# A change to a kernel

A Trainium2 kernel in raw Bass. Each change is traced through the code before it is run; then its result is given, and at the end why.

## The inputs

From the reference program:

~~~python
kernel_name = 'mk_perceiver_d1_seqx_r2_d4f21a'
~~~

The reference program's inputs, by name, type and shape:

~~~text
x: float32 [1, 512, 512]
ctx_768: float32 [1, 8192, 384]
L0_xattn_Wq: float32 [512, 512]
L0_xattn_bq: float32 [512]
L0_xattn_Wk: float32 [384, 512]
L0_xattn_bk: float32 [512]
L0_xattn_Wv: float32 [384, 512]
L0_xattn_bv: float32 [512]
L0_xattn_Wo: float32 [512, 512]
L0_xattn_bo: float32 [512]
L0_attn_Wq: float32 [512, 512]
L0_attn_Wk: float32 [512, 512]
L0_attn_Wv: float32 [512, 512]
L0_attn_Wo: float32 [512, 512]
L0_ffn_gate_w: float32 [512, 8]
L0_ffn_gate_b: float32 [8]
L0_ffn_w1: float32 [8, 512, 2048]
L0_ffn_b1: float32 [8, 2048]
L0_ffn_w2: float32 [8, 2048, 512]
L0_ffn_b2: float32 [8, 512]
~~~

## The kernel

This version passes the check below. Parts that the changes do not touch are left out, as marked.

~~~python
import numpy as np
import concourse.bass as bass
from concourse import mybir
from contextlib import ExitStack
F32 = mybir.dt.float32
F32R = mybir.dt.float32r
I32 = mybir.dt.int32
ALU = mybir.AluOpType
ACT = mybir.ActivationFunctionType
AX = mybir.AxisListType
P = 128
T, C, CK = 512, 512, 384
N = 8192
H, D = 16, 32
NT = T // P
NC = C // P
NK = CK // P
G, HG = NC, P // D
EPS = 1e-5
E, HID = 8, 2048
KB = 512
NB = N // KB
CB = KB // P
U = G * CB
RING = 8
WARM = 34
SP = 3
def bank(ps, i, n=512):
    return ps[:, i * 512:i * 512 + n]
# ... lines 30 to 33 left out
class LayerNorm:
    def __init__(self, s, ctx, name="ln"):
        nc = s.nc
        self.ps, self.eps, self.ident = s.ps, s.eps, s.ident
        self.stats, self.mv, self.std, self.rstd = \
            [ctx.enter_context(nc.sbuf_tensor(name + "_" + n, shape, F32))
             for n, shape in (("stats", [P, NT, 6]), ("mv", [P, NT, 2]), ("std", [P, NT]), ("rstd", [P, NT]))]
        (self.stats_done, self.mv_done, self.std_done, self.rstd_done, self.xn_done, self.turned, self.dve_kept,
         self.act_kept) = \
            [ctx.enter_context(nc.semaphore(name + "_" + n))
             for n in ("stats_done", "mv_done", "std_done", "rstd_done", "xn_done", "turned", "dve_kept", "act_kept")]
    def vector_moments(self, dve, before, src, tile=None):
# ... lines 46 to 54 left out
    def vector_normalise(self, dve, before, src, dst):
# ... lines 56 to 58 left out
        for t in range(NT):
            dve.tensor_scalar(dst[:, t, :], src[:, t, :], self.mv[:, t, 0:1], self.rstd[:, t:t + 1],
                              ALU.subtract, ALU.mult).then_inc(self.xn_done, 1)
# ... lines 62 to 73 left out
    def scalar_keep(self, act, before, dst):
        for k in range(1, NC, 2):
            act.wait_ge(self.turned, before * NC + k + 1)
            act.copy(dst[:, k, :], bank(self.ps, k)).then_inc(self.act_kept, 1)
    def wait_kept(self, eng, before):
        eng.wait_ge(self.dve_kept, (before + 1) * NC // 2)
        eng.wait_ge(self.act_kept, (before + 1) * NC // 2)
def cross_attention(s, d, wide, oacc, x1):
    nc, ps = s.nc, s.ps
    outer = ExitStack()
    with outer:
        def sb(ctx, name, shape, dt=F32):
            return ctx.enter_context(nc.sbuf_tensor(name, shape, dt))
        def sem(ctx, name):
            return ctx.enter_context(nc.semaphore(name))
        qs = wide[:, :, :].rearrange("p (j g) t -> p j g t", j=HG)
        qf = x1
        wk = [sb(outer, f"wk_{x}", [P, NK, C], F32R) for x in "hl"]
        wv = [sb(outer, f"wv_{x}", [P, NK, C], F32R) for x in "hl"]
# ... lines 93 to 95 left out
        with ExitStack() as ctx:
            ks = sb(ctx, "k_stack", [P, 2, HG, KB], F32R)
            khl = sb(ctx, "k_split", [P, 2, KB], F32R)
            early = sb(ctx, "early", [P, 2])
            vb = sb(ctx, "v", [P, CB, G, P])
            ch = [sb(ctx, f"ctx_h{i}", [P, NK, KB], F32R) for i in range(2)]
            cl_at = next_place(nc)
            cl = [sb(ctx, f"ctx_l{i}", [P, NK, KB], F32R) for i in range(2)]
            pr_at = next_place(nc)
            pr = [sb(ctx, f"probs{i}", [P, HG, T]) for i in range(RING - 1)] + [x1]
            names = ("ctx_loaded", "ch_done", "cl_done", "v_made", "k_made", "v_kept", "kh_kept", "kl_kept",
                     "sa_ready", "sb_ready", "ea_done", "eb_done", "pv_done", "o_kept", "den_added")
            (ctx_loaded, ch_done, cl_done, v_made, k_made, v_kept, kh_kept, kl_kept,
             sa_ready, sb_ready, ea_done, eb_done, pv_done, o_kept, den_added) = \
                [sem(ctx, n) for n in names]
            k_stacked = [sem(ctx, f"k_stacked{g}") for g in range(G)]
            names = ("x_in", "ctx0_in", "wv_in", "wk_in", "wq_in_q_out", "small_in", "consts", "w_high", "w_low",
                     "q_done", "q_copied", "q_split", "q_stacked_pool", "q_stacked_first",
                     "q_stacked_second", "ident_in")
            (x_in, ctx0_in, wv_in, wk_in, wq_in_q_out, small_in, consts, w_high, w_low,
             q_done, q_copied, q_split, q_stacked_pool, q_stacked_first, q_stacked_second, ident_in) = \
                [sem(ctx, n) for n in names]
            size = 4 * G * T
            def at(name, shape, offset, dt=F32):
                return nc.alloc_sbuf_tensor_at(name, shape, dt, offset=offset)[:, :, :]
            x, xn = [at(n, [P, NT, C], s.wide_at + i * size) for i, n in enumerate(("x_in", "xn1"))]
            wq, xnT = [at(n, [P, NC, C], pr_at + (1 + i) * size) for i, n in enumerate(("wq", "xnT1"))]
            khl_second = at("k_split_second", [P, 2, KB], pr_at + 5 * size, F32R)
# ... lines 124 to 130 stand in the diff
                return bank(ps, j)
            with nc.Block() as block:
                def k_halves(m):
                    return khl_second if isinstance(m, int) and m == 1 else khl[:, :, :]
                def v_bank(m):
                    return bank(ps, 6 if isinstance(m, int) and m < 2 else 7)
                def v_place(par, c, g):
                    return vb[:, c, g, :] if par == 0 else vb[:, g, c, :]
                def ctx_low(pool, b, par, k):
# ... lines 140 to 145 stand in the diff
                        for half in range(2):
                            src = (qh, ql)[half][g // 2][D * j:D * j + D, g % 2:g % 2 + n, :].bitcast(F32)
                            eng.dma_start(qs[64 * half:64 * half + 64, j, g:g + n, :].bitcast(F32)
                                          .rearrange("p g t -> p (g t)"),
                                          src.rearrange("p g t -> p (g t)").unsqueeze(1).broadcast_to([D, 2, n * T]))\
# ... lines 151 to 165 stand in the diff
                        sp.dma_start(craw[par], src).then_inc(ctx_loaded, 16)
                    rows = "(k p) n -> p k n"
                    sp.dma_start(x, d["x"].rearrange("(t p) c -> p t c", p=P)).then_inc(x_in, 16)
                    sp.dma_start(s.ident[:, :], d["ident"]).then_inc(ident_in, 16)
                    sp.dma_start(craw[0], ctxT[:, :, 0:KB]).then_inc(ctx0_in, 16)
                    sp.dma_start(wk_raw, d["Wk"].rearrange(rows, p=P)).then_inc(wk_in, 16)
                    sp.dma_start(wq, d["Wq"].rearrange(rows, p=P)).then_inc(wq_in_q_out, 16)
# ... lines 173 to 193 stand in the diff
                    blocks(NB // 2 - 1, last=True)
                    sp.wait_ge(wq_in_q_out, 32)
                @block.gpsimd
                def _(pool):
                    pool.memset(s.eps[:, :], EPS).then_inc(consts, 1)
                    pool.memset(s.ones[:, :], 1.0).then_inc(consts, 1)
# ... lines 200 to 205 stand in the diff
                        ctx_low(pool, 1, 1, k)
                    def blocks(it, last=False):
                        for par in range(2):
                            b = it * 2 + par
                            if not last:
                                for k in range(NK):
# ... lines 212 to 215 left out
                    blocks(NB // 2 - 1, last=True)
                @block.tensor
                def _(pe):
                    def product(b, par, kind, g, lo, hi):
                        if lo == 0:
                            if g == 0 and kind == "v":
                                pe.wait_ge(cl_done, b * NK + NK)
                            m = b * G + g
                            if isinstance(m, int) and m < 2:
                                if m:
                                    pe.wait_ge(v_kept if kind == "v" else kl_kept, m)
                            elif kind == "v":
                                pe.wait_ge(kl_kept, m)
                            else:
                                pe.wait_ge(v_kept, m + 1)
                        for m in range(lo, hi):
                            k, which = m // 3, m % 3
                            c = (ch, ch, cl)[which][par]
                            w = (wv if kind == "v" else wk)[(0, 1, 0)[which]]
                            cols = slice(g * P, g * P + P)
                            if kind == "v":
                                last = pe.matmul(v_bank(b * G + g), c[:, k, cols], w[:, k, :],
                                                 start=(m == 0), stop=(m == 8))
                            else:
                                last = pe.matmul(bank(ps, 7), w[:, k, cols], c[:, k, :],
                                                 start=(m == 0), stop=(m == 8))
                        if hi == 9:
                            last.then_inc(v_made if kind == "v" else k_made, 1)
                    def scores(b, g, c, pair):
                        n, q = b * G + g, 2 * c + pair
                        if q >= SP:
                            done, i = ((ea_done, eb_done)[(q - SP) % 2], n * CB + (q - SP) // 2 + 1)
                        else:
                            done, i = (ea_done, eb_done, None)[q], n * CB
                        if done is not None and not (isinstance(i, int) and i == 0):
                            pe.wait_ge(done, i)
                        if q == 0:
                            pe.wait_ge(k_stacked[g], b * SD + SD)
                        for j in range(2):
                            last = pe.matmul(sbank(2 * (q % SP) + j), ks[:, g % 2, 2 * pair + j, c * P:c * P + P],
                                             qs[:, 2 * pair + j, g, :], start=True, stop=True)
                        last.then_inc((sa_ready, sb_ready)[pair], 1)
                    def weighted(par, g, c):
                        for j in range(HG):
                            last = pe.matmul(ps[D * j:D * j + D, 6 * 512:7 * 512],
                                             v_place(par, c, g)[:, D * j:D * j + D], pr[(g * CB + c) % RING][:, j, :],
                                             start=(c == 0), stop=(c == CB - 1), tile_position=(0, D * j))
                        last.then_inc(pv_done, 1)
                    def group_weighted(b, par, g):
                        if isinstance(b, int) and b * G + g == 0:
                            pe.wait_ge(v_kept, 2)
                        else:
                            pe.wait_ge(o_kept, b * G + g)
                        for c in range(CB):
                            if g == 0 and c > 1:
                                pe.wait_ge(v_kept, b * CB + c + 1)
                            weighted(par, g, c)
                    pe.wait_ge(consts, 2)
                    for _ in range(WARM):
# ... lines 275 to 283 stand in the diff
                        for k in range(NC):
# ... lines 285 to 296 stand in the diff
                    def blocks(it, first=False, last=False):
                        for par in range(2):
                            b = it * 2 + par
                            end = last and par == 1
                            for g in range(G):
                                if first and par == 0 and g == 1:
                                    pe.wait_ge(q_stacked_second, 2 * 16 * HG)
# ... lines 304 to 311 stand in the diff
                                    scores(b, g, q // 2, q % 2)
                                    if first and par == 0 and g == 0:
                                        first_products(q)
                                        continue
                                    for kind, cuts in (("v", v_cuts), ("k", k_cuts)):
                                        if cuts[q + 1] > cuts[q] and not (end and g > 1):
                                            product(nb, npar, kind, ng, cuts[q], cuts[q + 1])
                                if g > 0:
                                    group_weighted(b, par, g - 1)
                                elif not (first and par == 0):
                                    group_weighted(b - 1, 1 - par, G - 1)
                    blocks(0, first=True)
# ... lines 324 to 327 left out
                    for c in range(CB):
                        pe.wait_ge(eb_done, NB * U - CB + c + 1)
                        weighted(1, G - 1, c)
                @block.scalar
                def _(act):
                    def keep_v(b, par, g):
                        act.wait_ge(v_made, b * CB + g + 1)
                        if not (isinstance(b, int) and b == 0):
                            act.wait_ge(pv_done, b * U - U + (g + 1) * CB)
                        if par == 0:
                            act.copy(vb[:, g, :, :], v_bank(b * G + g)).then_inc(v_kept, 1)
                        else:
                            act.copy(vb[:, :, g, :], bank(ps, 7).rearrange("p (q n) -> p q n", n=P)).then_inc(v_kept, 1)
                    def keep_kh(b, g):
                        m = b * G + g
                        act.wait_ge(k_made, m + 1)
                        if not (isinstance(m, int) and m < 2):
                            act.wait_ge(k_stacked[(g + 3) % G], b * SD + (SD if g else 0))
                        act.activation(k_halves(m)[:, 0, :], bank(ps, 7), ACT.Identity,
                                       bias=s.bk[:, g:g + 1]).then_inc(kh_kept, 1)
                    def exps(b, i, pair):
                        n = b * U + i
                        act.wait_ge((sa_ready, sb_ready)[pair], n + 1)
                        if not (isinstance(n, int) and n < RING) and pair == 0:
                            act.wait_ge(pv_done, n - RING + 1)
                            act.wait_ge(den_added, n - RING + 1)
                        at = (2 * i + pair) % (2 * CB) % SP
                        act.activation(pr[i % RING][:, 2 * pair:2 * pair + 2, :], ps[:, at * 1024:at * 1024 + 1024],
                                       ACT.Exp).then_inc((ea_done, eb_done)[pair], 1)
                    def ctx_high(par, k):
                        act.copy(ch[par][:, k, :], craw[par][:, k, :]).then_inc(ch_done, 1)
                    act.wait_ge(consts, 1)
                    act.activation(early[:, 0:1], s.eps[:, :], ACT.Sqrt)
                    s.ln.scalar_roots(act, 0)
                    act.wait_ge(ctx0_in, 16)
                    for k in range(NK):
                        ctx_high(0, k)
# ... lines 365 to 378 stand in the diff
                            end = last and par == 1
                            for i in range(U):
                                g, c = i // CB, i % CB
# ... lines 382 to 401 stand in the diff
                                    keep_kh(b, g + 2)
                                elif not end:
                                    keep_kh(b + 1, g - 2)
                                if g == 2 and not last:
                                    act.wait_ge(ctx_loaded, b * 16 + 32)
# ... lines 407 to 411 left out
                    blocks(0, first=True)
# ... lines 413 to 416 left out
                def _(dve):
                    def keep_kl(b, g):
                        m = b * G + g
                        dve.wait_ge(kh_kept, m + 1)
                        dve.scalar_tensor_tensor(k_halves(m)[:, 1, :], bank(ps, 7), s.bk[:, g:g + 1],
                                                 k_halves(m)[:, 0, :].bitcast(F32), ALU.add,
                                                 ALU.subtract).then_inc(kl_kept, 1)
                    def keep_o(b, g):
                        dve.wait_ge(pv_done, b * U + g * CB + CB)
                        if isinstance(b, int) and b == 0:
# ... lines 427 to 430 left out
                                          ALU.add).then_inc(o_kept, 1)
                    dve.wait_ge(x_in, 16)
                    s.ln.vector_moments(dve, 0, x)
                    s.ln.vector_normalise(dve, 0, x, xn)
                    dve.wait_ge(w_high, 1)
# ... lines 436 to 445 stand in the diff
                                          ALU.add, ALU.mult).then_inc(q_copied, 1)
                        dve.wait_ge(q_copied, 2 * g + 1)
                        dve.tensor_copy(qh[g // 2][:, g % 2, :], qf[:, g, :]).then_inc(q_copied, 1)
# ... lines 449 to 454 stand in the diff
                            b = it * 2 + par
                            end = last and par == 1
                            for i in range(U):
                                g, c = i // CB, i % CB
                                n = b * U + i
                                dve.wait_ge(eb_done, n + 1)
                                if first and par == 0 and c == 0:
# ... lines 462 to 466 left out
                                if c == 0:
                                    if g >= 2:
                                        if first and par == 0 and g == 2:
                                            dve.wait_ge(q_stacked_pool, 2 * 16 * HG)
# ... lines 471 to 479 stand in the diff
                                        keep_kl(b + 1, g - 2)
                    blocks(0, first=True)
                    with dve.Fori(1, NB // 2 - 1) as it:
                        blocks(it)
# ... lines 484 to 495 left out
def general_keys_values(s, d, kT_d, v_d, even):
    nc, ps = s.nc, s.ps
    with ExitStack() as ctx:
        def sb(name, shape, dt=F32):
            return ctx.enter_context(nc.sbuf_tensor(name, shape, dt))
        def sem(name):
            return again(s, name)
        wk, wv = sb("g_wk", [P, NK, C]), sb("g_wv", [P, NK, C])
        cx = sb("g_ctx", [P, NK, KB])
        kb, vb = sb("g_k", [P, G, KB]), sb("g_v", [P, CB, C])
# ... lines 506 to 508 left out
        with nc.Block() as block:
            @block.sync
            def _(sp):
                sp.dma_start(wk[:, :, :], d["Wk"].rearrange("(k p) n -> p k n", p=P)).then_inc(stored, 16)
                sp.dma_start(wv[:, :, :], d["Wv"].rearrange("(k p) n -> p k n", p=P)).then_inc(stored, 16)
                with sp.Fori(0, NB) as b:
                    sp.dma_start(cx[:, :, :], ctxT[:, :, bass.ds(b * KB, KB)]).then_inc(c_in, 16)
                    sp.wait_ge(kv_kept, b * (G + CB) + G + CB)
                    sp.dma_start(kT_d.rearrange("(g p) n -> p g n", p=P)[:, :, bass.ds(b * KB, KB)], kb[:, :, :])\
                      .then_inc(stored, 16)
                    sp.dma_start(v_d.rearrange("(b c p) n -> b p c n", p=P, c=CB)[bass.ds(b, 1)].squeeze(0),
                                 vb[:, :, :]).then_inc(stored, 16)
                sp.wait_ge(stored, NB * 32 + 32)
            @block.tensor
            def _(pe):
                pe.wait_ge(stored, 32)
                with pe.Fori(0, NB) as b:
                    pe.wait_ge(c_in, b * 16 + 16)
                    for g in range(G):
                        for k in range(NK):
                            last = pe.matmul(bank(ps, g), wk[:, k, g * P:g * P + P], cx[:, k, :],
                                             start=(k == 0), stop=(k == NK - 1))
                        last.then_inc(k_made, 1)
                    for c in range(CB):
                        for k in range(NK):
                            last = pe.matmul(bank(ps, 4 + c), cx[:, k, c * P:c * P + P], wv[:, k, :],
                                             start=(k == 0), stop=(k == NK - 1))
# ... lines 536 to 548 left out
            def _(dve):
                with dve.Fori(0, NB) as b:
                    dve.wait_ge(stored, b * 32 + 32)
                    for c in range(CB):
                        dve.wait_ge(v_made, b * CB + c + 1)
                        dve.tensor_copy(vb[:, c, :], bank(ps, 4 + c)).then_inc(kv_kept, 1)
def general_heads(s, d, kT_d, v_d, even, oacc):
    nc, ps = s.nc, s.ps
# ... lines 557 to 559 left out
    with ExitStack() as ctx:
        def sb(name, shape, dt=F32):
            return ctx.enter_context(nc.sbuf_tensor(name, shape, dt))
        def sem(name):
            return again(s, name)
        q, k, v = sb("g_qh", [D, P]), sb("g_kh", [D, N]), sb("g_vh", [P, N // P, D])
        sc, eq, pT = sb("g_sc", [P, N]), sb("g_eq", [P, N]), sb("g_pT", [P, N // P, P])
        ot, mt = sb("g_ot", [D, P]), sb("g_mt", [D, P])
# ... lines 568 to 576 left out
        with nc.Block() as block:
            @block.sync
            def _(sp):
                with sp.Fori(0, H) as h:
                    with sp.Fori(0, NT) as t:
                        r = h * NT + t
                        sp.wait_ge(stored, r * 32 + 32)
                        sp.dma_start(q[:, :], d["qT_d"][bass.ds(h * D, D), bass.ds(t * P, P)]).then_inc(loaded, 16)
                        sp.dma_start(k[:, :], kT_d[bass.ds(h * D, D), :]).then_inc(loaded, 16)
                        sp.dma_start(v[:, :, :], v_d.rearrange("(c p) n -> p c n", p=P)[:, :, bass.ds(h * D, D)])\
                          .then_inc(loaded, 16)
                        sp.wait_ge(o_kept, r * 2 + 2)
                        sp.dma_start(o_d[bass.ds(h * D, D), bass.ds(t * P, P)], ot[:, :]).then_inc(stored, 16)
                        sp.dma_start(m_d[bass.ds(h * D, D), bass.ds(t * P, P)], mt[:, :]).then_inc(stored, 16)
# ... lines 591 to 594 left out
            def _(pe):
                with pe.Fori(0, H) as h:
                    with pe.Fori(0, NT) as t:
# ... lines 598 to 614 left out
                        for c in range(N // P):
                            last = pe.matmul(ps[0:D, 0:P], v[:, c, :], pT[:, c, :], start=(c == 0),
                                             stop=(c == N // P - 1))
                        last.then_inc(o_made, 1)
                        for c in range(N // P):
                            last = pe.matmul(ps[0:D, 512:512 + P], v[:, c, :], even[:, :], start=(c == 0),
# ... lines 621 to 636 left out
            def _(dve):
                dve.memset(flag[:, :], 1.0).then_inc(step, 1)
                with dve.Fori(0, H) as h:
                    with dve.Fori(0, NT) as t:
# ... lines 641 to 663 left out
                        dve.tensor_copy(ot[:, :], ps[0:D, 0:P]).then_inc(o_kept, 1)
                        dve.tensor_copy(mt[:, :], ps[0:D, 512:512 + P]).then_inc(o_kept, 1)
# ... lines 666 to 679 left out
def sums(act, s, layer, g, junk, den, rden, junk_free):
    at = (layer * G + g) * 3
    for i, src in enumerate((den, rden)):
        if 2 * g + i:
            act.wait_ge(junk_free, 2 * g + i)
        act.activation(junk[:, :], src, ACT.Copy, accum_out=s.sums[:, at + i:at + i + 1]).then_inc(junk_free, 1)
def divide(dve, s, layer, g, out, o, rden):
    at = (layer * G + g) * 3 + 2
    return dve.tensor_tensor_reduce(out=out, in0=o, in1=rden, scale=1.0, scalar=0.0, op0=ALU.mult, op1=ALU.add,
                                    accum_out=s.sums[:, at:at + 1])
def test_and_output(s, d, oacc, dacc, x_out):
    nc, ps = s.nc, s.ps
    with ExitStack() as ctx:
        def sb(name, shape, dt=F32):
            return ctx.enter_context(nc.sbuf_tensor(name, shape, dt))
        def sem(name):
            return ctx.enter_context(nc.semaphore(name))
        rden = sb("rden", [P, G, T])
        on = sb("o_divided", [P, G, T])
# ... lines 699 to 704 left out
        braw = [sb(f"bias_{i}", [P, n]) for i, n in enumerate(wide_b)]
# ... lines 706 to 710 left out
        with nc.Block() as block:
# ... lines 712 to 763 left out
            def _(act):
# ... lines 765 to 770 left out
                for i in range(2):
                    act.copy(bh[i][:, :], braw[i][:, :]).then_inc(bias_high, 1)
def cross_output(s, d, oacc, x_out):
    nc, ps = s.nc, s.ps
    with ExitStack() as ctx:
        def sb(name, shape, dt=F32):
            return ctx.enter_context(nc.sbuf_tensor(name, shape, dt))
# ... lines 778 to 814 left out
def self_attention(s, d, x, x_out, bad):
    nc, ps = s.nc, s.ps
    with ExitStack() as ctx:
        def sb(name, shape, dt=F32):
            return ctx.enter_context(nc.sbuf_tensor(name, shape, dt))
        def sem(name):
            return ctx.enter_context(nc.semaphore(name))
# ... lines 822 to 824 left out
        COL = (0, 512, 1024, 896)
        qs = sb("q_stack_s", [P, HG, G, T], F32R)
        ks = sb("k_stack_s", [P, HG, G, T], F32R)
        v = sb("v_s", [P, NT, C])
        qh, ql = sb("qh_s", [P, G, T], F32R), sb("ql_s", [P, G, T], F32R)
# ... lines 830 to 848 left out
        (wh_done, wl_done, xh_kept, xl_kept, proj, q_step, k_step, ql_done, kl_done, v_kept, alibi_in, causal_in) = \
# ... lines 850 to 857 left out
        def stack_q(eng, g):
            eng.wait_ge(ql_done, g + 2)
            for j in range(HG):
                for first, part, copies in ((32, qh, 2), (96, ql, 1)):
                    src = part[D * j:D * j + D, g:g + 2, :].bitcast(F32).rearrange("p g t -> p (g t)")
                    if copies > 1:
                        src = src.unsqueeze(1).broadcast_to([D, copies, 2 * T])
                    eng.dma_start(qs[first:first + D * copies, j, g:g + 2, :].bitcast(F32)
                                  .rearrange("p g t -> p (g t)"), src).then_inc(q_in[g // 2], 16)
        def stack_k(eng, g):
            eng.wait_ge(kl_done, g + 2)
# ... lines 869 to 875 left out
        with nc.Block() as block:
# ... lines 877 to 890 left out
            def _(pool):
                for rows, stack in (("alibi_q", qs), ("alibi_k", ks)):
                    pool.dma_start(stack[0:32, :, :, :], d[rows]).then_inc(alibi_in, 16)
# ... lines 894 to 906 left out
            def _(pe):
# ... lines 908 to 939 left out
                def scores(h):
# ... lines 941 to 945 left out
                    for c in range(NT):
                        at = 1536 * (h % 2) + COL[c]
# ... lines 948 to 952 left out
                def over_keys(g, out, stationary):
                    for c in range(NT):
                        for j in range(HG):
                            h = g * HG + j
                            at = COL[c]
# ... lines 958 to 961 left out
                def denominators(g):
# ... lines 963 to 965 left out
                    over_keys(g, 7, lambda c, h: s.ones[:, 0:D]).then_inc(den_made, 1)
                def weighted(g):
                    if g:
                        pe.wait_ge(o_kept, g)
                    over_keys(g, 6, lambda c, h: v[:, c, h * D:h * D + D]).then_inc(o_made, 1)
                pe.wait_ge(alibi_in, 64)
                pe.wait_ge(v_kept, NT)
# ... lines 973 to 1000 left out
            def _(dve):
# ... lines 1002 to 1007 left out
                for g in range(G):
# ... lines 1009 to 1013 left out
                    dve.tensor_copy(qh[:, g, :], qf[:, g, :]).then_inc(q_step, 1)
# ... lines 1015 to 1018 left out
                    dve.tensor_tensor(khl[:, 1, g, :], bank(ps, 2 * g + 1), khl[:, 0, g, :].bitcast(F32),
                                      ALU.subtract).then_inc(kl_done, 1)
# ... lines 1021 to 1052 left out
            def _(act):
                act.wait_ge(s.w_loaded, 64)
                s.ln.scalar_roots(act, 1)
                act.copy(wh[0][:, :, :], w[0][:, :, :]).then_inc(wh_done, 1)
                act.copy(wh[1][:, :, :], w[1][:, :, :]).then_inc(wh_done, 1)
                for k in range(NC):
                    act.wait_ge(s.ln.turned, NC + k + 1)
                    act.copy(xnT[0][:, k, :], bank(ps, k)).then_inc(xh_kept, 1)
                act.copy(wh[2][:, :, :], w[2][:, :, :]).then_inc(wh_done, 1)
                act.activation(junk[:, 0:1], s.eps[:, :], ACT.Exp)
                for g in range(2):
                    act.wait_ge(proj, 2 * g + 2)
                    act.copy(khl[:, 0, g, :], bank(ps, 2 * g + 1)).then_inc(k_step, 1)
                for t in range(NT):
                    act.wait_ge(proj, 4 + t + 1)
                    act.copy(v[:, t, :], bank(ps, t)).then_inc(v_kept, 1)
                for g in range(2, G):
                    act.wait_ge(proj, NT + 2 * g + 2)
                    act.copy(khl[:, 0, g, :], bank(ps, 2 * g + 1)).then_inc(k_step, 1)
                def keep_den(g):
# ... lines 1073 to 1075 left out
                    at = (G + g) * 3
                    act.activation(den[g % 2][:, :], bank(ps, 7), ACT.Copy,
                                   accum_out=s.sums[:, at:at + 1]).then_inc(den_kept, 1)
                def keep_oh(g):
                    act.wait_ge(o_kept, g + 1)
                    act.copy(oTh[:, g, :], oT[:, g, :]).then_inc(oh_kept, 1)
                def sum_reciprocal(g):
# ... lines 1083 to 1085 left out
                    at = (G + g) * 3 + 1
                    act.activation(junk[:, :], rden[g % 2][:, :], ACT.Copy,
                                   accum_out=s.sums[:, at:at + 1]).then_inc(junk_free, 1)
                for h in range(H):
# ... lines 1090 to 1094 left out
                    if h == HG - 1:
                        act.copy(woh[:, :, :], w[3][:, :, :]).then_inc(wh_done, 1)
# ... lines 1097 to 1107 left out
def general_self(s, d, x, x_out):
    nc, ps = s.nc, s.ps
    with ExitStack() as ctx:
        def sb(name, shape, dt=F32):
            return ctx.enter_context(nc.sbuf_tensor(name, shape, dt))
# ... lines 1113 to 1119 left out
        ks = sb("Gk_stack_s", [P, HG, G, T], F32R)
        v = sb("Gv_s", [P, NT, C])
        qh, ql = sb("Gqh_s", [P, G, T], F32R), sb("Gql_s", [P, G, T], F32R)
# ... lines 1123 to 1133 left out
        wh_done, wl_done, xh_kept, xl_kept = [sem("G" + n) for n in ("wh_done_s", "wl_done_s", "xh_kept", "xl_kept")]
        strip_in = sem("Gstrip_in")
        first = [0, P, 512, 1024]
# ... lines 1137 to 1143 left out
        q_step, k_step, ql_done, kl_done = [sem("G" + n) for n in ("q_step", "k_step_s", "ql_done", "kl_done_s")]
        v_kept = sem("Gv_kept_s")
# ... lines 1146 to 1148 left out
            [sem("G" + n) for n in ("bias_done", "s_made", "m_done", "nm_done", "e_done", "r_done", "n_done", "np_done")]
        t_made, t_kept_a, t_kept_d, o_made, o_kept, y_made, x_done = \
            [sem("G" + n) for n in ("t_made", "t_kept_a", "t_kept_d", "o_made_s", "o_kept_s", "y_made_s", "x_done_s")]
        def stack_q(eng, g):
            eng.wait_ge(ql_done, g + 2)
            for j in range(HG):
                for half, part in enumerate((qh, ql)):
                    src = part[D * j:D * j + D, g:g + 2, :].bitcast(F32).rearrange("p g t -> p (g t)")
                    eng.dma_start(qs[64 * half:64 * half + 64, j, g:g + 2, :].bitcast(F32)
                                  .rearrange("p g t -> p (g t)"),
                                  src.unsqueeze(1).broadcast_to([D, 2, 2 * T])).then_inc(q_in[g // 2], 16)
        def stack_k(eng, g):
            eng.wait_ge(kl_done, g + 2)
# ... lines 1162 to 1167 left out
        with nc.Block() as block:
# ... lines 1169 to 1192 left out
            def _(dve):
# ... lines 1194 to 1199 left out
                for g in range(G):
# ... lines 1201 to 1204 left out
                    dve.tensor_copy(qh[:, g, :], qf[:, g, :]).then_inc(q_step, 1)
# ... lines 1206 to 1209 left out
                    dve.tensor_tensor(khl[:, 1, g, :], bank(ps, 2 * g + 1), khl[:, 0, g, :].bitcast(F32),
                                      ALU.subtract).then_inc(kl_done, 1)
            @block.scalar
            def _(act):
                act.wait_ge(w_again, 64)
                act.copy(wh[0][:, :, :], w[0][:, :, :]).then_inc(wh_done, 1)
                ln.scalar_roots(act, 0)
                act.copy(wh[1][:, :, :], w[1][:, :, :]).then_inc(wh_done, 1)
                for k in range(NC):
                    act.wait_ge(ln.turned, k + 1)
                    act.copy(xnT[0][:, k, :], bank(ps, k)).then_inc(xh_kept, 1)
                act.copy(wh[2][:, :, :], w[2][:, :, :]).then_inc(wh_done, 1)
                for g in range(G):
                    act.wait_ge(proj, 2 * g + 2)
                    act.copy(khl[:, 0, g, :], bank(ps, 2 * g + 1)).then_inc(k_step, 1)
                for t in range(NT):
                    act.wait_ge(proj, 2 * G + t + 1)
                    act.copy(v[:, t, :], bank(ps, t)).then_inc(v_kept, 1)
# ... lines 1228 to 1251 left out
        with nc.Block() as block:
# ... lines 1253 to 1257 left out
            def _(pe):
                def scores(h):
# ... lines 1260 to 1264 left out
                    for t in range(NT):
                        pe.matmul(ps[:, first[t]:first[t] + width[t]], qs[:, h % HG, h // HG, t * P:t * P + P],
                                  ks[:, h % HG, h // HG, 0:width[t]], start=True, stop=True).then_inc(s_made, 1)
                def turn(h):
# ... lines 1269 to 1273 left out
                    for c in range(NT):
                        for t in range(c, NT):
                            at = 1536 + tfirst[c] + (t - c) * P
# ... lines 1277 to 1357 left out
            def _(act):
                def keep(h):
# ... lines 1360 to 1365 left out
                    act.copy(pT[g % 2][:, j, 896:1280], ps[:, 1536 + 512:1536 + 512 + 384]).then_inc(t_kept_a, 1)
# ... lines 1367 to 1392 left out
def feed_forward(s, d, x, out):
    nc, ps = s.nc, s.ps
    HC = HID // 512
    TILES = T // P + E
    with ExitStack() as ctx:
        def sb(name, shape, dt=F32):
            return ctx.enter_context(nc.sbuf_tensor(name, shape, dt))
        def sem(name):
            return ctx.enter_context(nc.semaphore(name))
# ... lines 1402 to 1417 left out
        def high(act, n, i, wait_free=True):
# ... lines 1419 to 1424 left out
            act.copy(wh[i % HC][:, :, :], raw[i][:, :, :]).then_inc(wh_done, 1)
        def low(dve, n, i):
            dve.wait_ge(wh_done, n * WC + i + 1)
            dve.tensor_tensor(wl[i % HC][:, :, :], raw[i][:, :, :], wh[i % HC][:, :, :].bitcast(F32),
                              ALU.subtract).then_inc(wl_done, 1)
# ... lines 1430 to 1444 left out
        with ExitStack() as rc:
# ... lines 1446 to 1449 left out
            pos, place, span = rb("pos", [P, NT]), rb("place", [P, NT]), rb("span", [P, NT])
# ... lines 1451 to 1472 left out
            with nc.Block() as block:
# ... lines 1474 to 1529 left out
                def _(dve):
# ... lines 1531 to 1545 left out
                    dve.tensor_tensor(tmp[:, :, :], lg[:, :, :], row(m), ALU.subtract).then_inc(shifted, 1)
# ... lines 1547 to 1619 left out
        with ExitStack() as ec:
# ... lines 1621 to 1637 left out
            with nc.Block() as block:
# ... lines 1639 to 1657 left out
                def _(pool):
                    def at(table_d, index):
                        return dict(out_offset=None, in_=table_d,
                                    in_offset=bass.IndirectOffsetOnAxis(ap=read_now[:, index:index + 1], axis=0))
# ... lines 1662 to 1670 left out
                    with pool.Fori(0, tiles(pool)) as it:
# ... lines 1672 to 1677 left out
                        pool.indirect_dma_start(xr[:, :], **at(xn_d, 0)).then_inc(rows_in, 16)
                        pool.indirect_dma_start(res[:, :], **at(x_d, 1)).then_inc(before_in, 16)
# ... lines 1680 to 1749 left out
                def _(dve):
# ... lines 1751 to 1753 left out
                    with dve.Fori(0, tiles(dve)) as it:
                        def split_h(i):
# ... lines 1756 to 1758 left out
                            dve.scalar_tensor_tensor(hT[1][:, part, :], turned, 0.0, hT[0][:, part, :].bitcast(F32),
                                                     ALU.max, ALU.subtract).then_inc(hl_kept, 1)
# ... lines 1761 to 1773 left out
                def _(act):
# ... lines 1775 to 1777 left out
                    act.copy(started[:, :], x[:, 0, 0:1]).then_inc(w2_used, HC)
                    with act.Fori(0, tiles(act)) as it:
# ... lines 1780 to 1783 left out
                        for i in range(HC):
                            act.wait_ge(h_made, it * HC + i + 1)
                            act.copy(hs[i % 2][:, :], bank(ps, i % 2)).then_inc(h_kept, 1)
# ... lines 1787 to 1796 left out
def layer(nc, d, out):
    s = Stage()
    s.nc = nc
    with ExitStack() as ctx:
        def sb(name, shape, dt=F32):
            return ctx.enter_context(nc.sbuf_tensor(name, shape, dt))
        s.ps = ctx.enter_context(nc.psum_tensor("psum", [P, 4096], F32))
        s.ident = sb("ident", [P, P])
        s.cols = sb("cols", [P, 12])
# ... lines 1806 to 1821 left out
        s.oacc_at = next_place(nc)
# ... lines 1823 to 1839 left out
def kernel(**inputs):
# ... lines 1841 to 1870 left out
    at = np.broadcast_to(np.arange(T, dtype=np.float32), (3, H, T))
# ... lines 1872 to 1885 left out
~~~

## The check

Each version is built for the chip and then run in the instruction-level simulator with its race detector on. The run must end, and the outputs must be finite and agree with the reference within bounds. A version can fail by a data race, a semaphore race, a deadlock, NaN or inf, wrong values, a read of memory that it has not written, or a refusal by the build. The simulator fills memory that was never written with NaN and refuses most reads of bytes that still belong to an earlier tile.

## Change 1, to the kernel above

~~~diff
--- before.py
+++ after.py
@@ -124,7 +124,7 @@
             craw = [at(f"ctx_raw{i}", [P, NK, KB], cl_at + i * 4 * NK * KB) for i in range(2)]
             wv_raw, wk_raw = [at(n, [P, NK, C], dacc_at + i * size) for i, n in enumerate(("wv_raw", "wk_raw"))]
             oacc_at = s.oacc_at
-            qh, ql = [[at(f"{n}{i}", [P, 2, T], place + j * size // 2, F32R) for i, place in enumerate((pr_at + 4 * size, oacc_at))]
+            qh, ql = [[at(f"{n}{i}", [P, 2, T], place + j * size // 2, F32R) for i, place in enumerate((pr_at, oacc_at))]
                       for j, n in enumerate(("qh", "ql"))]
             SD = 16 * 2 * HG
             def sbank(j):
@@ -140,6 +140,15 @@
                     pool.wait_ge(ch_done, b * NK + k + 1)
                     pool.tensor_tensor(cl[par][:, k, :], craw[par][:, k, :], ch[par][:, k, :].bitcast(F32),
                                        ALU.subtract).then_inc(cl_done, 1)
+                def stack(eng, b, g):
+                    m = b * G + g
+                    eng.wait_ge(kl_kept, m + 1)
+                    if not (isinstance(m, int) and m < 2):
+                        eng.wait_ge(sb_ready, m * CB - CB)
+                    for j in range(HG):
+                        for half in range(2):
+                            eng.dma_start(ks[64 * half:64 * half + 64, g % 2, j, :].bitcast(F32),
+                                          k_halves(m)[D * j:D * j + D, :, :].bitcast(F32)).then_inc(k_stacked[g], 16)
                 def stack_q(eng, g, n, done):
                     eng.wait_ge(q_split, g + n)
                     for j in range(HG):
@@ -151,15 +160,6 @@
                                .then_inc(done, 16)
                 @block.sync
                 def _(sp):
-                    def stack(b, g):
-                        m = b * G + g
-                        sp.wait_ge(kl_kept, m + 1)
-                        if not (isinstance(m, int) and m < 2):
-                            sp.wait_ge(sb_ready, m * CB - CB)
-                        for j in range(HG):
-                            for half in range(2):
-                                sp.dma_start(ks[64 * half:64 * half + 64, g % 2, j, :].bitcast(F32),
-                                             k_halves(m)[D * j:D * j + D, :, :].bitcast(F32)).then_inc(k_stacked[g], 16)
                     def load(b, par):
                         sp.wait_ge(k_made, b * G - G)
                         src = ctxT[:, :, bass.ds(b * KB, KB)]
@@ -173,21 +173,20 @@
                     sp.dma_start(s.cols[:, :], d["cols"]).then_inc(small_in, 16)
                     sp.dma_start(wv_raw, d["Wv"].rearrange(rows, p=P)).then_inc(wv_in, 16)
                     sp.dma_start(craw[1], ctxT[:, :, KB:2 * KB]).then_inc(ctx_loaded, 16)
-                    stack(0, 0)
                     stack_q(sp, 0, 1, q_stacked_first)
-                    stack(0, 1)
+                    stack(sp, 0, 1)
                     sp.wait_ge(q_split, G)
                     sp.dma_start(d["qT_d"].rearrange("(g p) n -> p g n", p=P), qf[:, :, :]).then_inc(wq_in_q_out, 16)
                     def blocks(it, last=False):
                         for par in range(2):
                             b = it * 2 + par
-                            stack(b, 2)
-                            stack(b, 3)
+                            stack(sp, b, 2)
+                            stack(sp, b, 3)
                             if not last:
                                 load(b + 2, par)
                             if not (last and par == 1):
-                                stack(b + 1, 0)
-                                stack(b + 1, 1)
+                                stack(sp, b + 1, 0)
+                                stack(sp, b + 1, 1)
                     blocks(0)
                     with sp.Fori(1, NB // 2 - 1) as it:
                         blocks(it)
@@ -200,6 +199,7 @@
                     pool.wait_ge(s.ln.xn_done, NT)
                     for k in range(NK):
                         ctx_low(pool, 0, 0, k)
+                    stack(pool, 0, 0)
                     stack_q(pool, 1, 1, q_stacked_second)
                     stack_q(pool, 2, 2, q_stacked_pool)
                     for k in range(NK):
@@ -275,9 +275,6 @@
                         pe.matmul(bank(ps, 5, P), s.ones[:, :], s.ones[:, :], start=True, stop=True)
                     pe.wait_ge(ident_in, 16)
                     s.ln.tensor_turn(pe, 0, xn)
-                    pe.wait_ge(cl_done, NK)
-                    pe.wait_ge(w_low, 1)
-                    product(0, 0, "k", 0, 0, 9)
                     pe.wait_ge(wq_in_q_out, 16)
                     s.ln.wait_kept(pe, 0)
                     for g in range(G):
@@ -285,12 +282,17 @@
                             last = pe.matmul(bank(ps, g), wq[:, k, g * P:g * P + P], xnT[:, k, :],
                                              start=(k == 0), stop=(k == NC - 1))
                         last.then_inc(q_done, 1)
+                        if g == 0:
+                            pe.wait_ge(cl_done, NK)
+                            pe.wait_ge(w_low, 1)
+                            product(0, 0, "k", 0, 0, 9)
+                    product(0, 0, "k", 1, 0, 9)
                     pe.wait_ge(q_copied, 3)
                     pe.wait_ge(q_stacked_first, 16 * 2 * HG)
                     def first_products(q):
-                        for kind, g, lo, hi in ((), (), (("k", 1, 0, 5),), (("k", 1, 5, 9),),
-                                                (("v", 0, 0, 5),), (("v", 0, 5, 9),), (("v", 1, 0, 5),),
-                                                (("v", 1, 5, 9), ("v", 2, 0, 9), ("k", 2, 0, 9)))[q]:
+                        for kind, g, lo, hi in ((), (("v", 0, 0, 5),), (("v", 0, 5, 9),), (("v", 1, 0, 5),),
+                                                (("v", 1, 5, 9),), (("v", 2, 0, 4),), (("v", 2, 4, 9),),
+                                                (("k", 2, 0, 9),))[q]:
                             if kind == "v" and g + lo == 0:
                                 pe.wait_ge(w_low, 2)
                             product(0, 0, kind, g, lo, hi)
@@ -304,8 +306,8 @@
                                 if first and par == 0 and g == 2:
                                     pe.wait_ge(q_stacked_pool, 2 * 16 * HG)
                                 nb, npar, ng = (b, par, g + 2) if g < 2 else (b + 1, 1 - par, g - 2)
-                                v_cuts = (0, 0, 0, 5, 9, 9, 9, 9, 9)
-                                k_cuts = (0, 0, 0, 0, 0, 0, 3, 6, 9)
+                                v_cuts = (0, 0, 4, 9, 9, 9, 9, 9, 9)
+                                k_cuts = (0, 0, 0, 0, 0, 3, 5, 7, 9)
                                 for q in range(2 * CB):
                                     if first and par == 0 and g == 0 and q == 1:
                                         pe.wait_ge(q_copied, 2 * G - 1)
@@ -365,14 +367,15 @@
                     act.wait_ge(wk_in, 16)
                     act.copy(wk[0][:, :, :], wk_raw).then_inc(w_high, 1)
                     s.ln.scalar_keep(act, 0, xnT)
-                    act.wait_ge(small_in, 16)
-                    keep_kh(0, 0)
                     act.wait_ge(wv_in, 16)
                     act.copy(wv[0][:, :, :], wv_raw).then_inc(w_high, 1)
                     act.activation(early[:, 1:2], s.eps[:, :], ACT.Exp)
+                    act.wait_ge(small_in, 16)
+                    keep_kh(0, 0)
                     act.wait_ge(ctx_loaded, 16)
                     for k in range(NK):
                         ctx_high(1, k)
+                    keep_kh(0, 1)
                     def blocks(it, first=False, last=False):
                         for par in range(2):
                             b = it * 2 + par
@@ -382,20 +385,15 @@
                                 if first and par == 0 and i == RING - 1:
                                     act.wait_ge(wq_in_q_out, 32)
                                 exps(b, i, 0)
-                                exps(b, i, 1)
                                 if first and par == 0 and g == 0:
-                                    if c == 1:
-                                        keep_kh(0, 1)
-                                    if c == 2:
-                                        keep_v(0, 0, 0)
-                                    if c == 3:
-                                        keep_v(0, 0, 1)
-                                        keep_v(0, 0, 2)
+                                    if c > 0:
+                                        keep_v(0, 0, c - 1)
                                 elif c == 1:
                                     if g < 2:
                                         keep_v(b, par, g + 2)
                                     elif not end:
                                         keep_v(b + 1, 1 - par, g - 2)
+                                exps(b, i, 1)
                                 if c < CB - 1:
                                     continue
                                 if g < 2:
@@ -436,10 +434,6 @@
                     dve.tensor_tensor(wk[1][:, :, :], wk_raw, wk[0][:, :, :].bitcast(F32), ALU.subtract)\
                        .then_inc(w_low, 1)
                     s.ln.vector_keep(dve, 0, xnT)
-                    keep_kl(0, 0)
-                    dve.wait_ge(w_high, 2)
-                    dve.tensor_tensor(wv[1][:, :, :], wv_raw, wv[0][:, :, :].bitcast(F32), ALU.subtract)\
-                       .then_inc(w_low, 1)
                     for g in range(G):
                         dve.wait_ge(q_done, g + 1)
                         dve.tensor_scalar(qf[:, g, :], bank(ps, g), s.bq[:, g:g + 1], float(D) ** -0.5,
@@ -449,6 +443,12 @@
                         dve.wait_ge(q_copied, 2 * g + 2)
                         dve.tensor_tensor(ql[g // 2][:, g % 2, :], qf[:, g, :], qh[g // 2][:, g % 2, :].bitcast(F32),
                                           ALU.subtract).then_inc(q_split, 1)
+                        if g == 0:
+                            keep_kl(0, 0)
+                    keep_kl(0, 1)
+                    dve.wait_ge(w_high, 2)
+                    dve.tensor_tensor(wv[1][:, :, :], wv_raw, wv[0][:, :, :].bitcast(F32), ALU.subtract)\
+                       .then_inc(w_low, 1)
                     dve.wait_ge(w_low, 2)
                     def blocks(it, first=False, last=False):
                         for par in range(2):
@@ -471,9 +471,7 @@
                                         keep_o(b, g - 2)
                                     elif not (first and par == 0):
                                         keep_o(b - 1, g + 2)
-                                if first and par == 0 and i == 1:
-                                    keep_kl(0, 1)
-                                if c == (3 if first and par == 0 and g == 0 else 2):
+                                if c == 2:
                                     if g < 2:
                                         keep_kl(b, g + 2)
                                     elif not end:
~~~

### Trace

1. The hunks in order.
 - `qh, ql`: first pair moved from `pr_at + 4 * size` to `pr_at`; the second stays at `oacc_at`.
 - `stack` becomes shared, with an engine argument (`ks`, `kl_kept`, `sb_ready`, `k_stacked`).
 - sync: `stack(0, 0)` leaves; the other calls pass `sp`.
 - gpsimd: gains `stack(pool, 0, 0)` ahead of its two `stack_q` calls.
 - tensor prologue: k product 0 moves after Q group 0; k product 1 follows the Q loop (bank 7, `k_made`).
 - `first_products`: re-cut, without k 1.
 - `v_cuts`/`k_cuts`: earlier and shifted.
 - scalar: `keep_kh(0, 0)` later, `keep_kh(0, 1)` in the prologue, `keep_v` between the two `exps`.
 - vector: `keep_kl(0, 0)` inside the q loop after g 0; `keep_kl(0, 1)` and the wv low split after it; `keep_kl` always at c 2 in the blocks.

2. Address of the new `qh`. `size = 4 * G * T` = 8192 bytes, and `probs{i}` is `[P, HG, T]` F32, also 8192 bytes, so `pr[0]` is bytes 0..8191 from `pr_at`. `qh[0]` is `[P, 2, T]`, bytes 0..4095; `ql[0]`, at `j * size // 2`, is bytes 4096..8191. They fill `pr[0]` exactly. `wq` is in `pr[1]`, `xnT` in `pr[2]`, `khl_second` in `pr[5]`, `qf` in `pr[7]`: no overlap among the early tenants. The question is whether the last user of `qh[0]`/`ql[0]` is ordered before the first `exps` into `pr[0]`.

3. Users of that place. The vector engine writes `qh[0][:, 0]`, `ql[0][:, 0]` at g 0 and `qh[0][:, 1]`, `ql[0][:, 1]` at g 1. DMA reads the first half in `stack_q(sp, 0, 1, q_stacked_first)` and the second in `stack_q(pool, 1, 1, q_stacked_second)`, which waits `q_split >= 2`.

4. First writer of `pr[0]`: `exps(0, 0, 0)`. It waits `sa_ready >= 1` only, since n = 0 < RING skips the `pv_done` and `den_added` waits. It writes `pr[0][:, 0:2, :]`, bytes 0..4095, precisely all of `qh[0]`. What does `sa_ready` 1 imply? The tensor engine has passed `q_copied >= 3`, `q_stacked_first >= 128` and `k_stacked[0] >= 128`.
 - `q_copied` 3 is the `tensor_scalar` of g 1; the copy into `qh[0][:, 1, :]` is increment 4, still to come.
 - `q_stacked_first` covers group 0 only.
 - `k_stacked[0]` covers `stack(pool, 0, 0)`, issued before the pool's `stack_q(1)`, so it says nothing of that later one.
 
 The wait that covers group 1 is `pe.wait_ge(q_stacked_second, 2 * 16 * HG)`, at `g == 1`, eight score steps later.

5. Could the scalar engine be held by something else before it? Its own queue has `keep_kh(0, 0)` and `keep_kh(0, 1)`. The latter waits `k_made >= 2`; product k 1 waits `kl_kept >= 1`, from `keep_kl(0, 0)`, which ends the g 0 trip of the vector loop. That precedes the g 1 trip, so g 1 is not covered. The only `wq_in_q_out` wait is at i = RING - 1 = 7. Nothing closes it: `exps(0, 0, 0)` is unordered both with the vector copy into `qh[0][:, 1, :]` and with the gpsimd DMA reading it.

6. The second half: `exps(0, 0, 1)` writes `ql[0]`'s bytes after `sb_ready >= 1`. Scores step 1 follows `q_copied >= 2 * G - 1` = 7, the first operation of g 3. The g 1 vector write of `ql` is earlier: the gate for `q_split` is not waited for by the tensor engine, but the chain of in-order vector work places it ahead in issue. The DMA read of `ql[0][:, 1]` has no such order at all; the Trainium skill's page on DMA says that data is only known moved once the full completion count has arrived, and that count is not awaited here.

7. The old place for comparison: `pr[4]` is first written at i = 4, g 1, whose scores follow the `q_stacked_second` wait. That wait closed the old overlay; it stands too late for `pr[0]`.

8. Prologue deadlock? Vector g 0, then `keep_kl(0, 0)` waits `kh_kept` 1; scalar waits `k_made` 1; the tensor engine makes it after Q group 0 with `cl_done >= 3` and `w_low >= 1`, both from earlier work. Product k 1 waits `kl_kept` 1, then `keep_kh(0, 1)`, then `keep_kl(0, 1)`. `w_low` 2 follows, needing `w_high` 3-style counts no higher than 2, set by the scalar copy ahead of `keep_kh(0, 0)`. No cycle.

9. First trips: v 0 ends at q 2; `exps(0, 1, 0)` needs only scores 2, then `keep_v(0, 0, 0)` runs; v 1 at q 3 waits `v_kept` 1, and scores 3 waits `ea_done` 1. v 1 ends at q 4, v 2 at q 6 (bank 7, `kl_kept` 2), `keep_v(0, 0, 2)` at c 3 after scores 6, and k 2 at q 7 waits `v_kept` 3. It proceeds.

10. Middle trip: v is cut over q 1 and 2, `keep_v` at c 1 comes after `exps` pair 0 (q 2). Scores 4 needs `eb_done` of c 0, already passed; k at q 4 waits `v_kept`; scores 5 needs `ea_done` of c 1, issued before `keep_v`. Scores 6 needs `eb_done` of c 1, after `keep_v`, which needs q 2's product. No cycle. In the last block, `end and g > 1` drops products and `elif not end` drops their keeps together.

11. Gpsimd `stack(pool, 0, 0)`: a plain F32 DMA between SBUF tensors, legal on that queue. It reads `khl` after `kl_kept >= 1`. Its eight increments give `k_stacked[0]` = 128 = `SD`; the sync engine's next use of that semaphore waits `sb_ready >= 12`, after scores that already waited for 128. That closes.

12. Weighing: no stall, build objection or foreign count appears earlier. The unordered pair in steps 4 and 5 exists on every schedule: the scalar engine's first exponentials over `qh[0]` against group 1's copy and its stacking DMA. A race detector should report this before any wrong score could reach an output. The forecast is a data race in SBUF.

Verdict before the run: it fails with a data race (chance of passing: 4 in 100).

### Result

The version failed with a data race.

~~~text
RaceCondition: Single-core race (core 0)
READ(cols) without proper synchronization with prior op WRITE(cols) that updates small_in to 16, but this READ only waited on small_in >= 0. The prior op is SDMA packets on HWDGE queue of SP (qSPDynamicHW) engines 0,1,2,3,4,5,6,7,8,9,10,11,12,13,14,15 (#5 on engine 0).
Prior Instruction I-74 :  SP DMACopy out=[dt.float32@cols_set:[[12, 128], [1, 12]]] in=[dt.float32@in_cols_set:[[12, 128], [1, 12]]] queue=qSPDynamicHW mode=Copy oob_is_err=True cce_op=AluOpType.bypass single_packet=False ant_dge_precooked=True  update:S[small_in]+=16
Current Instruction I-3129 : DVE TensorScalarPtr wait:S[q_done]>=1 out=[dt.float32@x1_set:[[2048, 128], [1, 512]]] in=[dt.float32@psum_set:[[4096, 128], [1, 512]], dt.float32@cols_set:[[12, 128], [1, 1]], 0.1767766952966369] op0=AluOpType.add reverse0=False op1=AluOpType.mult reverse1=False apply_transpose=False is_tensor_scalar_addr=False is_scalar_tensor_tensor=False is_tensor_tensor_scan=False negate_second_output=False  update:S[q_copied]++1
~~~

## Trying a fix

The vector engine's `tensor_scalar` for q reads `cols` (`s.bq[:, g:g + 1]`) with nothing ordering it after the load of `s.cols` that takes `small_in` to 16; the read waited only for `small_in` >= 0 and `q_done` >= 1. Before the change, `keep_kl(0, 0)` preceded the q loop: it waits `kh_kept` 1, which the scalar engine gives after `act.wait_ge(small_in, 16)`. Moving `keep_kl(0, 0)` behind group 0's arithmetic removed that indirect wait. The vector engine must now wait itself, before the loop; a wait on another engine would restore the old coupling. Separately, steps 4 and 5 of the trace hold: `exps(0, 0, 0)` can overwrite `qh[0]` at `pr_at` before group 1 is copied and stacked. That placement line is itself a fault, and `pr[4]` has the needed `q_stacked_second` gate.

~~~diff
--- before.py
+++ after.py
@@ -125,5 +125,5 @@
             wv_raw, wk_raw = [at(n, [P, NK, C], dacc_at + i * size) for i, n in enumerate(("wv_raw", "wk_raw"))]
             oacc_at = s.oacc_at
-            qh, ql = [[at(f"{n}{i}", [P, 2, T], place + j * size // 2, F32R) for i, place in enumerate((pr_at, oacc_at))]
+            qh, ql = [[at(f"{n}{i}", [P, 2, T], place + j * size // 2, F32R) for i, place in enumerate((pr_at + 4 * size, oacc_at))]
                       for j, n in enumerate(("qh", "ql"))]
             SD = 16 * 2 * HG
@@ -435,4 +435,5 @@
                        .then_inc(w_low, 1)
                     s.ln.vector_keep(dve, 0, xnT)
+                    dve.wait_ge(small_in, 16)
                     for g in range(G):
                         dve.wait_ge(q_done, g + 1)
~~~

The new wait counts the only printed increment of `small_in`, from a load issued before sync can block, so it closes the bias read without a cycle. At `pr_at + 4 * size` the halves are first overwritten at i = 4, behind `q_stacked_second` 128. No space or count changes. The remaining risk is a hidden fault in the reordered products, or `k_stacked[0]` now being raised from two queues; the recounted waits order both, so passing is likely. Chance of passing: 84 in 100.

The patched version stopped with an error in the simulator.

~~~text
RuntimeError: Attempt to update semaphore #125 k_stacked0 but it's being used by a software dma
~~~

### A second try, on top of the first

The first try's two faults no longer show in the message, and another that they hid now does. `stack(pool, 0, 0)` issues eight DMAs from the gpsimd queue, a software DMA, each adding 16 to `k_stacked[0]`. The next user, `stack(sp, b + 1, 0)`, adds to that same semaphore from the sync queue, and the simulator refuses: `k_stacked0` is "being used by a software dma". The counts in step 11 are ordered, but ownership is separate from order. Either a new semaphore or one issuing queue would do. A new one would shift the count in `scores` and in `keep_kh` for every block, so the pool call is the line at fault and moves to sync. `q_stacked_first`, `q_stacked_second` and `q_stacked_pool` each have one issuing queue.

~~~diff
--- before.py
+++ after.py
@@ -175,4 +175,5 @@
                     sp.dma_start(craw[1], ctxT[:, :, KB:2 * KB]).then_inc(ctx_loaded, 16)
                     stack_q(sp, 0, 1, q_stacked_first)
+                    stack(sp, 0, 0)
                     stack(sp, 0, 1)
                     sp.wait_ge(q_split, G)
@@ -200,5 +201,4 @@
                     for k in range(NK):
                         ctx_low(pool, 0, 0, k)
-                    stack(pool, 0, 0)
                     stack_q(pool, 1, 1, q_stacked_second)
                     stack_q(pool, 2, 2, q_stacked_pool)
~~~

Every `k_stacked` increment now comes from sync, with the total still `SD` per block. Sync waits `q_split` 1 and then `kl_kept` 1, which the vector engine reaches in that order, so no cycle forms; `stack(sp, 0, 1)` follows with `kl_kept` 2. The shared helper and the new product order stay. A race hidden behind the simulator's stop is the main risk, but the recounted bank and `khl` waits hold, so passing is likely. Chance of passing: 88 in 100.

The patched version passed the check.

The last run confirms that the patched version passes the check; it was not run on a chip. The patch removes both reported faults. It gives up gpsimd's issue of `stack(0, 0)` and the `pr_at` place; a semaphore of its own could keep the former, which was not run. No run tested the `qh` hunk alone, so it is not proven that the check needs it. The first try's "must now wait itself" and "a wait on another engine would restore the old coupling" are too strict: a `small_in` wait on the tensor engine ahead of the Q products would reach the vector engine through `q_done`, with `keep_kl(0, 0)` left where the change put it. "The first try's two faults no longer show" is false: only the `cols` read had shown in a message.

## Why change 1 failed

A wait covers a load if its chain goes back to a wait for the load's full count; the Trainium skill's DMA page gives the rule, and after the change no wait ahead of the `cols` read had such a chain. Before the change `keep_kl(0, 0)`, ahead of the q loop, carried that chain. By that page a chip could read stale biases too, if the load came late; not run.

The second fault's rule is read from the simulator's message: a semaphore in use by a software DMA takes no update from another queue, however well its counts are ordered. The message does not name the updater; that it was sync follows from the printed calls, and the version with every increment on sync passed.

The trace in hindsight. The outcome was reached by a cause other than the reported one: steps 4 and 5 decided it on `pr[0]` over `qh[0]`, while the message names `cols`.

Step 12's "A race detector should report this" was not put to the test, as the run stopped at the `cols` read; its list of earlier faults leaves out that unordered read. Step 8 followed the moved `keep_kl(0, 0)` for cycles only and did not ask which wait it had carried to the vector engine. Step 11 called the gpsimd DMA legal and closed `k_stacked[0]` on order alone, without asking whether sync may add to a semaphore that a software DMA uses; the first try's run refused it.

The overlay that steps 2 to 5 describe recounts correctly on the printed lines, but no message reported it. The patched version does not have it, since `qh, ql` return to `pr_at + 4 * size`, where the `q_stacked_second` wait precedes the scores for `pr[4]`.

To carry over. When a block is moved later on one engine, list the waits that reached that engine through it, such as `kh_kept` standing for `small_in`, and check each access that now runs before the block, including reads of constant columns loaded by DMA. When a DMA moves to another engine, check also which queues raise its semaphore.
